# A change to a kernel

A Trainium2 kernel in Tile for eight cores. Each change is traced through the code before it is run; then its result is given, and at the end why.

## The inputs

From the reference program:

~~~python
kernel_name = 'mk_perceiver_d1_seqx_r4_9c2898'
~~~

The reference program's inputs, by name, type and shape, before any split over the cores:

~~~text
x: bfloat16 [16, 64, 1024]
ctx_4096: bfloat16 [16, 1024, 1024]
L0_xattn_x1_scale: bfloat16 [1]
L0_xattn_x1_zp: bfloat16 [1]
L0_xattn_x2_scale: bfloat16 [1]
L0_xattn_x2_zp: bfloat16 [1]
L0_attn_Wqkv: bfloat16 [1024, 1088]
L0_attn_Wo: bfloat16 [1024, 1024]
L0_ffn_weight: bfloat16 [1024, 1024]
L0_ffn_bias: bfloat16 [1024]
L0_ffn_gate_w: bfloat16 [8, 1024]
L0_ffn_in_channel_scale: bfloat16 [8, 1024]
L0_ffn_out_channel_scale: bfloat16 [8, 1024]
~~~

## The kernel

This version passes the check below.

~~~python
import numpy as np
import ml_dtypes
import concourse.tile as tile
from concourse import mybir
from concourse.libnrt import PhysicalAddress, get_dma_mask_from_physical, logical_to_physical_core_id
F32 = mybir.dt.float32
BF = mybir.dt.bfloat16
HF = mybir.dt.float16
ALU = mybir.AluOpType
ACT = mybir.ActivationFunctionType
AX = mybir.AxisListType
ENG = mybir.EngineType
NEG = -1e30
EPS = 1e-5
MAGIC = 1024.0
def input_shard_spec():
    ax = ("core_a", "core_b", "hbm")
    return {"x": (ax, None, None), "ctx_4096": (ax, None, None), "L0_ffn_weight": (ax, None)}
def _consts():
    bf = ml_dtypes.bfloat16
    r = np.arange(64)
    mB = np.where(r[None, :] > r[:, None], NEG, 0.0)
    slopes = 2.0 ** (-0.25 * (np.arange(32) + 1.0))
    def pad(m):
        o = np.zeros((128, m.shape[1]))
        o[:m.shape[0]] = m
        return o
    dd = np.concatenate([np.eye(64), np.eye(64)], axis=1)
    bl = np.concatenate([dd, np.ones((3, 128))])
    tl = np.concatenate([dd, np.tile(np.tile(r, 2)[None, :], (3, 1))])
    main = np.concatenate([np.eye(128), pad(mB), pad(mB.T), pad(bl), pad(tl)], axis=1).astype(bf)
    def split3(v):
        v = v.astype(np.float64)
        hi = v.astype(bf)
        r1 = v - hi.astype(np.float64)
        lo = r1.astype(bf)
        return np.stack([hi, lo, (r1 - lo.astype(np.float64)).astype(bf)])
    order = [hb * 4 + j for j in range(4) for hb in range(8)]
    sB = split3((slopes[order][:, None] * r[None, :]).reshape(-1))
    sT = split3(np.repeat(slopes[order], 64))
    rows = np.concatenate([sB, sT], axis=1).astype(bf)
    return main, rows
def kernel(tc, ins, outs):
    nc = tc.nc
    V, S, G, T = nc.vector, nc.scalar, nc.gpsimd, nc.tensor
    out = outs[0]
    x_d, ctx_d = ins["x"], ins["ctx_4096"]
    wqkv_d, wo_d = ins["L0_attn_Wqkv"], ins["L0_attn_Wo"]
    w_d, bias_d, gw_d = ins["L0_ffn_weight"], ins["L0_ffn_bias"], ins["L0_ffn_gate_w"]
    ics_d, ocs_d = ins["L0_ffn_in_channel_scale"], ins["L0_ffn_out_channel_scale"]
    main_np, rows_np = _consts()
    main_d = nc.inline_tensor(main_np, name="k_main")
    rows_d = nc.inline_tensor(rows_np, name="k_rows")
    with tc.tile_pool(name="sb", bufs=1) as sb, \
         tc.tile_pool(name="ps", bufs=1, space=tile.bass.MemoryType.PSUM) as ps:
        def bank(i, shape, dt=F32):
            return ps.tile(shape, dt, tag=f"bank{i}", name=f"bank{i}")
        def st(shape, dt, name):
            return sb.tile(shape, dt, name=name)
        S.preload_act_table_set("natural_log_exp_and_others")
        def load(q, o, i):
            return q.dma_start(out=o, in_=i)
        x_sb = st([128, 1024], BF, "x_sb")
        sc = st([128, 4], BF, "sc")
        main = st([128, 512], BF, "main")
        wsh = st([128, 1024], BF, "wsh")
        wqkv = st([128, 8, 1088], BF, "wqkv")
        wo = st([128, 8, 1024], BF, "wo")
        bias = st([128, 1024], BF, "bias")
        NCH, CW = 4, 256
        ctx = [st([128, 2, 8, CW], BF, f"ctx{c}") for c in range(NCH)]
        snames = ["L0_xattn_x1_scale", "L0_xattn_x1_zp", "L0_xattn_x2_scale", "L0_xattn_x2_zp"]
        pieces = [(c, k0, b) for c in range(NCH) for k0 in (0, 4) for b in range(2)]
        def load_piece(c, k0, b):
            load(nc.sync, ctx[c][:, b, k0:k0 + 4],
                 ctx_d[b, k0 * 128:(k0 + 4) * 128, c * CW:(c + 1) * CW].rearrange("(kt p) n -> p kt n", p=128))
        load(nc.sync, x_sb[:], x_d[:, :, :].rearrange("b s d -> (b s) d"))
        load(nc.gpsimd, sc[:, 1:2], ins[snames[1]][:].partition_broadcast(128))
        for i in (2, 3, 0):
            load(nc.scalar, sc[:, i:i + 1], ins[snames[i]][:].partition_broadcast(128))
        for p in pieces:
            load_piece(*p)
        for i in range(2):
            load(nc.sync, wqkv[:, 2 * i:2 * i + 2], wqkv_d[i * 256:(i + 1) * 256, :].rearrange("(kt p) n -> p kt n", p=128))
        load(nc.sync, wsh[:], w_d[:, :])
        woS = st([128, 1024], BF, "woS")
        pid = nc.sync.partition_id()
        load(nc.sync, woS[:], wo_d[:, :].rearrange("(g blk d) n -> blk g d n", g=4, blk=8)[tile.bass.ds(pid, 1)].rearrange("a g d n -> (a g) d n"))
        for i in range(2, 4):
            load(nc.sync, wqkv[:, 2 * i:2 * i + 2], wqkv_d[i * 256:(i + 1) * 256, :].rearrange("(kt p) n -> p kt n", p=128))
        wo_v = wo_d[:, :].rearrange("(g blk d) n -> g d blk n", g=4, blk=8)
        for g in range(4):
            load(nc.sync, wo[g * 32:(g + 1) * 32], wo_v[g])
        load(nc.sync, bias[:], bias_d[:].partition_broadcast(128))
        cB = st([67, 32, 64], BF, "cB")
        cT = st([67, 32, 64], BF, "cT")
        load(nc.gpsimd, main[:, 0:128], main_d[:, 0:128])
        load(nc.gpsimd, main[:, 128:512], main_d[:, 128:512])
        load(nc.gpsimd, cB[64:67].rearrange("p a b -> p (a b)"), rows_d[:, 0:2048])
        load(nc.gpsimd, cT[64:67].rearrange("p a b -> p (a b)"), rows_d[:, 2048:4096])
        gw = st([8, 1024], BF, "gw")
        load(nc.gpsimd, gw[:], gw_d[:, :])
        ics = st([8, 1024], BF, "ics")
        load(nc.gpsimd, ics[:], ics_d[:, :])
        ocs = st([8, 1024], BF, "ocs")
        load(nc.gpsimd, ocs[:], ocs_d[:, :])
        ident = main[:, 0:128]
        blh = main[0:67, 256:384]
        tlh = main[0:67, 384:512]
        epst = st([128, 1], F32, "epst")
        vz = st([128, 2, 33], BF, "vz")
        scf = st([128, 4], F32, "scf")
        s1, z1, s2, z2 = (scf[:, i:i + 1] for i in range(4))
        der = st([128, 8], F32, "der")
        inv1, inv2, zm1, zm2, s12, nsz = (der[:, i:i + 1] for i in range(6))
        bn1 = st([128, 2, 6], F32, "bn1")
        bn2 = st([128, 4, 6], F32, "bn2")
        mv1 = st([128, 2], F32, "mv1")
        mv2 = st([128, 2], F32, "mv2")
        lr1 = st([128, 2], F32, "lr1")
        lr2 = st([128, 2], F32, "lr2")
        ab = st([128, 2], F32, "ab")
        qa = st([128, 1024], HF, "qa")
        q1c = st([128, 1024], HF, "q1c")
        rs = st([128, 2], F32, "rs")
        identh = st([128, 128], HF, "identh")
        q1T = st([128, 8, 128], HF, "q1T")
        xb = st([128, 1024], F32, "xb")
        x1 = st([128, 1024], F32, "x1")
        gwT = st([128, 8, 8], BF, "gwT")
        wmine = st([128, 1024], BF, "wmine")
        wall = st([128, 8, 1024], BF, "wall")
        wbmine = st([128, 16], BF, "wbmine")
        wball = st([128, 8, 16], BF, "wball")
        every = st([128, 8, 1024], BF, "every")
        mine = st([128, 1024], BF, "mine")
        xn = st([128, 1024], BF, "xn2")
        xT = st([128, 8, 128], BF, "xT2")
        nmr = st([128, 1], F32, "nmr")
        wk4 = st([128, 8, 4, 32], BF, "wk4")
        qT = st([128, 8, 128], BF, "qT")
        kT = st([128, 128], BF, "kT")
        nm = st([128, 32], BF, "nm")
        mxS = st([128, 128], BF, "mxS")
        PT = st([128, 4, 8, 64], BF, "PT")
        rd = st([128, 4, 8], F32, "rd")
        av = st([128, 4, 8, 32], BF, "av")
        aT = st([128, 8, 128], BF, "aT")
        wbf = st([128, 1], F32, "wbf")
        x1m = st([128, 1024], BF, "x1m")
        onesb = st([128, 1], BF, "onesb")
        def rstd(lr, var, **kw):
            S.activation(lr[:, 0:1], var, ACT.Ln, bias=epst[:], **kw)
            S.activation(lr[:, 1:2], lr[:, 0:1], ACT.Exp, scale=-0.5)
            return lr[:, 1:2]
        def piece_ap(i):
            c, k0, b = pieces[i]
            raw = ctx[c][:, b, k0:k0 + 4]
            return raw, raw.bitcast(HF)
        def qscale(i, eng):
            raw, qf = piece_ap(i)
            if eng is not S:
                eng.tensor_scalar(qf, raw, inv2, zm2, ALU.mult, ALU.add)
            else:
                S.activation(qf, raw, ACT.Identity, bias=zm2, scale=inv2)
        def qclip(i):
            _, qf = piece_ap(i)
            V.tensor_scalar(qf, qf, MAGIC, MAGIC + 255.0, ALU.max, ALU.min)
        def filler(n, o):
            for _ in range(n):
                T.matmul(o, lhsT=ident, rhs=main[:, 0:256], start=True, stop=True, skip_group_check=True)
        def s1_mm(c, k0):
            for kt in range(k0, k0 + 4):
                for b in range(2):
                    T.matmul(acc[c][b * 64:(b + 1) * 64], lhsT=q1T[:, kt, b * 64:(b + 1) * 64], rhs=ctx[c][:, b, kt].bitcast(HF),
                             start=kt == 0, stop=kt == 7)
        def evac1(c):
            sl = slice(c * CW, (c + 1) * CW)
            V.scalar_tensor_tensor(x1[:, sl], acc[c][:], s12, xb[:, sl], ALU.mult, ALU.add)
            V.bn_stats(bn2[:, c], x1[:, sl])
        with tc.manual_schedule(engines={ENG.PE, ENG.Activation, ENG.DVE}), \
             tc.collective(replica_groups=[list(range(8))], shared_outs=[wball[:], wall[:], every[:]], sems=6) as cc:
            with tc.manual_schedule(engines={ENG.Pool}):
                V.memset(epst[:], EPS)
                G.memset(onesb[:], 1.0)
                V.memset(vz[:], 0.0)
                V.memset(vz[0:64, 0, 32:33], 1.0)
                V.memset(vz[64:128, 1, 32:33], 1.0)
                for i in range(2):
                    V.bn_stats(bn1[:, i], x_sb[:, i * 512:(i + 1) * 512])
                V.bn_aggr(mv1[:], bn1[:])
                m1, r1 = mv1[:, 0:1], rstd(lr1, mv1[:, 1:2])
                V.tensor_copy(scf[:, 2:4], sc[:, 2:4])
                V.reciprocal(inv2, s2)
                V.tensor_scalar(zm2, z2, MAGIC, None, ALU.add)
                qscale(0, V)
                qscale(1, S)
                V.tensor_copy(scf[:, 0:2], sc[:, 0:2])
                V.reciprocal(inv1, s1)
                V.tensor_scalar(zm1, z1, MAGIC, None, ALU.add)
                qclip(0)
                V.tensor_tensor(ab[:, 0:1], r1, inv1, ALU.mult)
                V.tensor_tensor(s12, s1, s2, ALU.mult)
                V.scalar_tensor_tensor(ab[:, 1:2], ab[:, 0:1], m1, zm1, ALU.mult, ALU.subtract)
                V.scalar_tensor_tensor(nsz, s12, -1.0, zm2, ALU.mult, ALU.mult)
                V.tensor_scalar(qa[:], x_sb[:], ab[:, 0:1], ab[:, 1:2], ALU.mult, ALU.subtract)
                qscale(2, S)
                qscale(3, G)
                V.tensor_copy(identh[:], ident)
                V.tensor_scalar(qa[:], qa[:], MAGIC, MAGIC + 255.0, ALU.max, ALU.min)
                qclip(1)
                V.tensor_scalar(q1c[:], qa[:], zm1, None, ALU.subtract)
                qt = bank(4, [128, 8, 128], HF)
                for kt in range(8):
                    T.transpose(qt[:, kt], q1c[:, kt * 128:(kt + 1) * 128], identh[:])
                qscale(4, V)
                qclip(2)
                qscale(5, S)
                qclip(4)
                S.copy(q1T[:, 0:4], qt[:, 0:4])
                V.tensor_copy(q1T[:, 4:8], qt[:, 4:8])
                ones = st([128, 1], HF, "ones")
                G.memset(ones[:], 1.0)
                rsp = bank(5, [128, 1])
                fb = bank(7, [128, 256])
                acc = [bank(c, [128, CW]) for c in range(NCH)]
                qclip(3)
                qscale(7, G)
                qscale(6, S)
                s1_mm(0, 0)
                for kt in range(8):
                    T.matmul(rsp[:], lhsT=q1T[:, kt], rhs=ones[:], start=kt == 0, stop=kt == 7)
                qscale(8, V)
                qclip(5)
                V.tensor_tensor(rs[:, 1:2], rsp[:], nsz, ALU.mult)
                onef = st([128, 1], F32, "onef")
                V.memset(onef[:], 1.0)
                for c in range(4):
                    sl = slice(c * 256, c * 256 + 256)
                    G.tensor_scalar(xb[:, sl], x_sb[:, sl], onef[:], rs[:, 1:2], ALU.mult, ALU.add)
                s1_mm(0, 4)
                filler(2, fb[:])
                qscale(9, S)
                qclip(8)
                qclip(6)
                qclip(7)
                s1_mm(1, 0)
                filler(2, fb[:])
                qscale(10, S)
                qclip(9)
                evac1(0)
                s1_mm(1, 4)
                filler(2, fb[:])
                qscale(11, G)
                qscale(12, S)
                qscale(13, S)
                qclip(10)
                evac1(1)
                s1_mm(2, 0)
                filler(2, fb[:])
                qclip(12)
                qclip(11)
                s1_mm(2, 4)
                filler(2, fb[:])
                qscale(14, V)
                qclip(13)
                qclip(14)
                s1_mm(3, 0)
                qscale(15, V)
                qclip(15)
                filler(1, fb[:])
                s1_mm(3, 4)
                evac1(2)
                evac1(3)
                G.tensor_copy(cB[0:64], main[0:64, 128:192].unsqueeze(1).to_broadcast([64, 32, 64]))
                G.tensor_copy(cT[0:64], main[0:64, 192:256].unsqueeze(1).to_broadcast([64, 32, 64]))
            sB = []
            for j in range(4):
                s = bank(4 + j, [128, 8, 64])
                T.matmul(s[:], lhsT=blh, rhs=cB[:, j * 8:(j + 1) * 8], start=True, stop=False, skip_group_check=True)
                sB.append(s)
            kv = bank(1, [128, 512])
            V.bn_aggr(mv2[:], bn2[:])
            m2, r2 = mv2[:, 0:1], rstd(lr2, mv2[:, 1:2])
            V.scalar_tensor_tensor(nmr[:], m2, -1.0, r2, ALU.mult, ALU.mult)
            V.tensor_scalar(xn[:, 0:512], x1[:, 0:512], m2, r2, ALU.subtract, ALU.mult)
            S.activation(xn[:, 512:768], x1[:, 512:768], ACT.Identity, bias=nmr[:], scale=r2)
            V.tensor_scalar(xn[:, 768:1024], x1[:, 768:1024], m2, r2, ALU.subtract, ALU.mult)
            tpa = bank(0, [128, 8, 128], BF)
            fk = kv[:, 192:448]
            filler(2, fk)
            tpw = bank(2, [128, 8, 128], BF)
            for ht in range(8):
                T.transpose(tpw[:, ht], wsh[:, ht * 128:(ht + 1) * 128], ident)
            tpg = bank(3, [128, 8, 8], BF)
            for kt in range(8):
                T.transpose(tpg[:, kt], gw[:, kt * 128:(kt + 1) * 128], ident[0:8, 0:8])
            filler(4, fk)
            for kt in range(8):
                T.transpose(tpa[:, kt], xn[:, kt * 128:(kt + 1) * 128], ident)
                if kt == 3:
                    filler(1, fk)
            S.copy(gwT[:], tpg[:])
            S.activation(wmine[:, 0:1024], tpw[:].rearrange("p a b -> p (a b)"), ACT.Sign)
            V.tensor_copy(xT[:, 0:4], tpa[:, 0:4])
            V.tensor_copy(xT[:, 4:8], tpa[:, 4:8])
            filler(3, fk)
            S.activation(woS[:], woS[:], ACT.Identity, scale=-1.0 / 1024.0, accum_out=wbf[:])
            S.activation(wbmine[:], wbf[:].to_broadcast([128, 16]), ACT.Copy)
            inc = cc.remote_dma_broadcast_einops(
                wball[:], wbmine[:],
                remote_sem=cc.sems[0], repeat="R p f -> S p R f")
            cc.wait_inc(cc.sems[0], inc, acquire=[wball[:]])
            inc = cc.remote_dma_broadcast_einops(
                wall[:], wmine[:],
                remote_sem=cc.sems[5], repeat="R p f -> S p R f")
            cc.wait_inc(cc.sems[5], inc, acquire=[wall[:]])
            for i in range(4):
                wk_ins = G.tensor_copy(wk4[:, 2 * i:2 * i + 2], wqkv[:, 2 * i:2 * i + 2, 1024:1056].unsqueeze(2).to_broadcast([128, 2, 4, 32]))
            qp = [bank(2, [128, 4, 128]), bank(3, [128, 4, 128])]
            for kt in range(8):
                f, l = kt == 0, kt == 7
                T.matmul(kv[:, 0:128], lhsT=wk4[:, kt].rearrange("p a b -> p (a b)"), rhs=xT[:, kt], start=f, stop=l, skip_group_check=True)
                for m in (4, 5, 6, 7, 0, 1, 2, 3):
                    T.matmul(qp[m // 4][:, m % 4], lhsT=wqkv[:, kt, m * 128:(m + 1) * 128], rhs=xT[:, kt],
                             start=f and m % 4 == 0, stop=l, skip_group_check=True)
                T.matmul(kv[:, 128:160], lhsT=xT[:, kt], rhs=wqkv[:, kt, 1056:1088], start=False, stop=l, skip_group_check=True)
            S.activation(kT[:], kv[:, 0:128], ACT.Copy, scale=32.0 ** -0.5)
            S.copy(qT[:, 4:8], qp[1][:])
            V.tensor_copy(qT[:, 0:4], qp[0][:])
            for b in range(2):
                bp = slice(b * 64, (b + 1) * 64)
                S.copy(vz[bp, b, 0:32], kv[bp, 128:160])
            sT = [bank(j, [128, 8, 64]) for j in range(4)]
            def sT_const(j):
                T.matmul(sT[j][:], lhsT=tlh, rhs=cT[:, j * 8:(j + 1) * 8], start=True, stop=False, skip_group_check=True)
            filler(5, sT[0][:, 0:4])
            sT_const(0)
            for hb in range(8):
                for j in range(4):
                    for b in range(2):
                        jp, bq = slice(32 * j, 32 * j + 32), slice(64 * b, 64 * b + 64)
                        T.matmul(sB[j][bq, hb], lhsT=qT[jp, hb, bq], rhs=kT[jp, bq], start=False, stop=hb == 7,
                                 skip_group_check=True, tile_position=(32 * j, 64 * b))
            for j in range(1, 4):
                sT_const(j)
            def sT_qk(j):
                for b in range(2):
                    jp, bq = slice(32 * j, 32 * j + 32), slice(64 * b, 64 * b + 64)
                    T.matmul(sT[j][bq], lhsT=kT[jp, bq], rhs=qT[jp, :, bq], start=False, stop=False,
                             skip_group_check=True, tile_position=(32 * j, 64 * b))
            mp, pv = [None] * 4, [None] * 4
            def vmax(j):
                V.tensor_reduce(nm[:, j * 8:(j + 1) * 8], sB[j][:], AX.X, ALU.max, negate=True)
            def mx_T(j):
                mp[j] = bank(4 + j, [128, 128], BF)
                T.transpose(mp[j][32 * j:32 * j + 8, :], nm[:, j * 8:(j + 1) * 8], ident)
            def mx_copy(j, eng):
                p8 = slice(32 * j, 32 * j + 8)
                (S.copy if eng is S else V.tensor_copy)(mxS[p8, :], mp[j][p8, :])
            def sel(j):
                p8 = slice(32 * j, 32 * j + 8)
                for hb in range(8):
                    for b in range(2):
                        bq = slice(64 * b, 64 * b + 64)
                        T.matmul(sT[j][bq, hb], lhsT=ident[p8, 32 * j + hb:32 * j + hb + 1].to_broadcast([8, 64]), rhs=mxS[p8, bq],
                                 start=False, stop=hb == 7, skip_group_check=True, tile_position=(32 * j, 64 * b))
            def exp(j):
                S.activation(PT[:, j], sT[j][:], ACT.Exp)
            def PV(j):
                pv[j] = bank(4 + j, [128, 8, 33]) if j else pv4[:, 0:264].rearrange("p (a b) -> p a b", b=33)
                for hb in range(8):
                    for b in range(2):
                        T.matmul(pv[j][b * 64:(b + 1) * 64, hb], lhsT=PT[:, j, hb], rhs=vz[:, b], start=True, stop=True, skip_group_check=True)
            def norm(j):
                V.reciprocal(rd[:, j], pv[j][:, :, 32])
                V.tensor_tensor(av[:, j].rearrange("p (h g) d -> p g h d", h=2),
                                pv[j][:, :, 0:32].rearrange("p (g h) d -> p g h d", h=2),
                                rd[:, j].rearrange("p (g h) -> p g h", h=2).unsqueeze(3).to_broadcast([128, 4, 2, 32]), ALU.mult)
            def a_T(j):
                for half in range(2):
                    T.transpose(tpx[:, 4 * half + j], av[:, j, half * 4:half * 4 + 4].rearrange("p a b -> p (a b)"), ident)
            def a_copy(j, eng):
                (S.copy if eng is S else V.tensor_copy)(aT[:, j:j + 5:4], tpx[:, j:j + 5:4])
            opb = [None] * 4
            def Wo(c, j):
                if j == 0:
                    opb[c] = bank(c, [128, 2, 128])
                for blk in (j, j + 4):
                    for i in range(2):
                        T.matmul(opb[c][:, i], lhsT=wo[:, blk, (2 * c + i) * 128:(2 * c + i + 1) * 128], rhs=aT[:, blk],
                                 start=blk == 0 and i == 0, stop=False, skip_group_check=True)
            def mean(j):
                for blk in (j, j + 4):
                    T.matmul(mo[:], lhsT=aT[:, blk], rhs=wball[:, blk, 0:1], start=blk == 0, stop=blk == 7)
            def x1_T(c):
                for i in range(2):
                    T.matmul(opb[c][:, i], lhsT=x1m[:, (2 * c + i) * 128:(2 * c + i + 1) * 128], rhs=ident,
                             start=False, stop=True, skip_group_check=True)
            vmax(0)
            vmax(1)
            mx_T(0)
            mx_copy(0, S)
            for j in range(4):
                sT_qk(j)
            vmax(2)
            vmax(3)
            mx_T(1)
            mx_copy(1, S)
            sel(0)
            exp(0)
            pv4 = bank(4, [128, 512])
            def pf(n):
                for _ in range(n):
                    T.matmul(pv4[:], lhsT=ident, rhs=main[:], start=True, stop=True, skip_group_check=True)
            mx_T(2)
            mx_copy(2, V)
            sel(1)
            exp(1)
            pf(1)
            mx_T(3)
            mx_copy(3, V)
            PV(0)
            norm(0)
            sel(2)
            exp(2)
            sel(3)
            exp(3)
            PV(1)
            norm(1)
            tpx = bank(4, [128, 8, 128], BF)
            a_T(0)
            a_copy(0, S)
            PV(2)
            norm(2)
            Wo(0, 0)
            Wo(1, 0)
            PV(3)
            norm(3)
            a_T(1)
            a_copy(1, S)
            Wo(2, 0)
            Wo(3, 0)
            a_T(2)
            a_copy(2, S)
            for c in range(4):
                Wo(c, 1)
            a_T(3)
            a_copy(3, S)
            for c in range(4):
                Wo(c, 2)
            mo = bank(5, [128, 1])
            cm = st([128, 1], F32, "cm")
            for j in range(4):
                mean(j)
            V.tensor_tensor(cm[:], mo[:], m2, ALU.subtract)
            for c in range(4):
                sl = slice(c * 256, c * 256 + 256)
                V.tensor_scalar(x1m[:, sl], x1[:, sl], cm[:], None, ALU.add)
            x3T = st([128, 8, 128], BF, "x3T")
            sqT = st([128, 8, 128], BF, "sqT")
            Wo(0, 3)
            Wo(1, 3)
            Wo(2, 3)
            x1_T(0)
            x1_T(1)
            Wo(3, 3)
            x1_T(2)
            x1_T(3)
            lg = bank(6, [128, 8])
            ss = bank(7, [128, 1])
            def logit(c):
                for kt in (2 * c, 2 * c + 1):
                    T.matmul(lg[:], lhsT=x3T[:, kt], rhs=gwT[:, kt], start=kt == 0, stop=kt == 7)
            def sumsq(c):
                for kt in (2 * c, 2 * c + 1):
                    T.matmul(ss[:], lhsT=sqT[:, kt], rhs=onesb[:, 0:1], start=kt == 0, stop=kt == 3)
            for c in range(4):
                k2 = slice(2 * c, 2 * c + 2)
                if c % 2 == 0:
                    V.tensor_copy(x3T[:, k2], opb[c][:])
                else:
                    S.copy(x3T[:, k2], opb[c][:])
            for c in range(4):
                k2 = slice(2 * c, 2 * c + 2)
                if c % 2 == 0:
                    V.tensor_tensor(sqT[:, k2], x3T[:, k2], x3T[:, k2], ALU.mult)
                elif c == 1:
                    G.tensor_tensor(sqT[:, k2], x3T[:, k2], x3T[:, k2], ALU.mult)
                else:
                    S.activation(sqT[:, k2], x3T[:, k2], ACT.Square)
            x2t = bank(5, [128, 8, 128], BF)
            ff = bank(4, [128, 256])
            logit(0)
            logit(1)
            filler(2, ff[:])
            logit(2)
            logit(3)
            filler(1, ff[:])
            sumsq(0)
            sumsq(2)
            filler(1, ff[:])
            sumsq(3)
            sumsq(1)
            for kt in range(8):
                T.transpose(x2t[:, kt], x3T[:, kt], ident)
            lr3 = st([128, 2], F32, "lr3")
            r3 = rstd(lr3, ss[:], scale=1.0 / 1024.0)
            nmx = st([128, 2], F32, "nmx")
            V.tensor_reduce(nmx[:, 0:1], lg[:], AX.X, ALU.max, negate=True)
            lgs = st([128, 8], F32, "lgs")
            V.tensor_scalar(lgs[:], lg[:], nmx[:, 0:1], None, ALU.add)
            E_ = st([128, 8], BF, "E_")
            filler(3, ff[:])
            Z = st([128, 4], F32, "Z")
            S.activation(E_[:], lgs[:], ACT.Exp, scale=r3, accum_out=Z[:, 0:1])
            x2b = st([128, 1024], F32, "x2b")
            def resid(half):
                sl = slice(half * 512, half * 512 + 512)
                V.scalar_tensor_tensor(x2b[:, sl], x2t[:, half * 4:half * 4 + 4].rearrange("p a b -> p (a b)"), cm[:], bias[:, sl],
                                       ALU.subtract, ALU.add)
            resid(0)
            rp = bank(3, [8, 128], BF)
            T.transpose(rp[:], E_[:], ident)
            filler(2, ff[:])
            ET = st([8, 128], BF, "ET")
            V.tensor_copy(ET[:], rp[:])
            V.reciprocal(Z[:, 1:2], Z[:, 0:1])
            G.tensor_scalar(Z[:, 3:4], r3, Z[:, 1:2], Z[:, 1:2], ALU.mult, ALU.mult)
            xsT = st([128, 8, 128], BF, "xsT")
            isp = [bank(0, [128, 4, 128]), bank(1, [128, 4, 128])]
            for half in range(2):
                for k4 in range(4):
                    kt = half * 4 + k4
                    T.matmul(isp[half][:, k4], lhsT=ics[:, kt * 128:(kt + 1) * 128], rhs=ET[:], start=True, stop=True)
                for q in range(2):
                    V.tensor_tensor(xsT[:, half * 4 + 2 * q:half * 4 + 2 * q + 2], isp[half][:, 2 * q:2 * q + 2],
                                    x3T[:, half * 4 + 2 * q:half * 4 + 2 * q + 2], ALU.mult)
            resid(1)
            osc = st([128, 1024], F32, "osc")
            def oscale(half):
                sl = slice(half * 512, half * 512 + 512)
                osp = bank(2 if half == 0 else 3, [128, 512])
                T.matmul(osp[:], lhsT=ET[:], rhs=ocs[:, sl], start=True, stop=True)
                S.activation(osc[:, sl], osp[:], ACT.Copy, scale=Z[:, 3:4])
            tmp = st([128, 1024], F32, "tmp")
            for c in range(4):
                sl = slice(c * 256, c * 256 + 256)
                y = bank((6, 7, 0, 1)[c], [128, 2, 128])
                for kt in range(8):
                    if c == 0 and kt in (0, 2):
                        oscale(kt // 2)
                    T.matmul(y[:], lhsT=xsT[:, kt], rhs=wall[:, 2 * c:2 * c + 2, kt * 128:(kt + 1) * 128], start=kt == 0, stop=kt == 7)
                V.tensor_tensor(tmp[:, sl], y[:].rearrange("p a b -> p (a b)"), osc[:, sl], ALU.mult)
                V.tensor_tensor(mine[:, sl], tmp[:, sl], x2b[:, sl], ALU.add)
            outv = out[:, :, :].rearrange("(r b) s d -> (b s) r d", r=8)
            for arm in tc.SwitchCoreId([ENG.Pool, ENG.SP], n=128):
                rank = arm.logical % 8
                root = PhysicalAddress.from_phys(
                    logical_to_physical_core_id(arm.logical - rank, arm.node_id_4), node_id=arm.node_id_4)
                if rank == 0:
                    cc.wait_entry_barrier(synchronizes=[every[:]])
                    for c in range(4):
                        sl = slice(c * 256, c * 256 + 256)
                        mask = 0
                        tot = 0
                        for r in range(1, 8):
                            ph = logical_to_physical_core_id(arm.logical + r, arm.node_id_4)
                            tot += bin(get_dma_mask_from_physical(ph, int(arm) % 128)).count("1")
                        nc.sync.dma_start(out=outv[:, 0, sl], in_=mine[:, sl])
                        cc.wait_inc(cc.sems[1 + c], tot, acquire=[every[:, :, sl]])
                        nc.sync.dma_start(out=outv[:, 1:8, sl], in_=every[:, 1:8, sl])
                else:
                    m = get_dma_mask_from_physical(int(arm) % 128, root.phys)
                    for c in range(4):
                        sl = slice(c * 256, c * 256 + 256)
                        cc.remote_dma(every[:, rank, sl], mine[:, sl], remote_sem=cc.sems[1 + c],
                                      pid=root.pnc, routing_id=root.rid, dma_engine_mask=m)
~~~

## The check

Each version is built for the chip and then run in the instruction-level simulator with its race detector on. The run must end, and the outputs must be finite and agree with the reference within bounds. A version can fail by a data race, a semaphore race, a deadlock, NaN or inf, wrong values, a read of memory that it has not written, or a refusal by the build. The simulator fills memory that was never written with NaN and refuses most reads of bytes that still belong to an earlier tile. Tile gives a tile its slot at its first write; tiles of one tag take their slots in the order in which the code first writes them, while other ready work may be reordered; a deadlock over slots is found when the kernel is built.

## Change 1, to the kernel above

~~~diff
--- before.py
+++ after.py
@@ -28,7 +28,8 @@
     dd = np.concatenate([np.eye(64), np.eye(64)], axis=1)
     bl = np.concatenate([dd, np.ones((3, 128))])
     tl = np.concatenate([dd, np.tile(np.tile(r, 2)[None, :], (3, 1))])
-    main = np.concatenate([np.eye(128), pad(mB), pad(mB.T), pad(bl), pad(tl)], axis=1).astype(bf)
+    bones = np.kron(np.eye(2), np.ones((64, 64)))
+    main = np.concatenate([np.eye(128), pad(mB), pad(mB.T), pad(bl), pad(tl), bones, dd.T], axis=1).astype(bf)
     def split3(v):
         v = v.astype(np.float64)
         hi = v.astype(bf)
@@ -62,7 +63,7 @@
             return q.dma_start(out=o, in_=i)
         x_sb = st([128, 1024], BF, "x_sb")
         sc = st([128, 4], BF, "sc")
-        main = st([128, 512], BF, "main")
+        main = st([128, 704], BF, "main")
         wsh = st([128, 1024], BF, "wsh")
         wqkv = st([128, 8, 1088], BF, "wqkv")
         wo = st([128, 8, 1024], BF, "wo")
@@ -95,7 +96,7 @@
         cB = st([67, 32, 64], BF, "cB")
         cT = st([67, 32, 64], BF, "cT")
         load(nc.gpsimd, main[:, 0:128], main_d[:, 0:128])
-        load(nc.gpsimd, main[:, 128:512], main_d[:, 128:512])
+        load(nc.gpsimd, main[:, 128:704], main_d[:, 128:704])
         load(nc.gpsimd, cB[64:67].rearrange("p a b -> p (a b)"), rows_d[:, 0:2048])
         load(nc.gpsimd, cT[64:67].rearrange("p a b -> p (a b)"), rows_d[:, 2048:4096])
         gw = st([8, 1024], BF, "gw")
@@ -107,6 +108,8 @@
         ident = main[:, 0:128]
         blh = main[0:67, 256:384]
         tlh = main[0:67, 384:512]
+        bones = main[:, 512:640]
+        dd = main[:, 640:704]
         epst = st([128, 1], F32, "epst")
         vz = st([128, 2, 33], BF, "vz")
         scf = st([128, 4], F32, "scf")
@@ -141,7 +144,7 @@
         qT = st([128, 8, 128], BF, "qT")
         kT = st([128, 128], BF, "kT")
         nm = st([128, 32], BF, "nm")
-        mxS = st([128, 128], BF, "mxS")
+        dg = st([128, 4, 8, 64], BF, "dg")
         PT = st([128, 4, 8, 64], BF, "PT")
         rd = st([128, 4, 8], F32, "rd")
         av = st([128, 4, 8, 32], BF, "av")
@@ -349,22 +352,14 @@
                     jp, bq = slice(32 * j, 32 * j + 32), slice(64 * b, 64 * b + 64)
                     T.matmul(sT[j][bq], lhsT=kT[jp, bq], rhs=qT[jp, :, bq], start=False, stop=False,
                              skip_group_check=True, tile_position=(32 * j, 64 * b))
-            mp, pv = [None] * 4, [None] * 4
+            pv = [None] * 4
             def vmax(j):
                 V.tensor_reduce(nm[:, j * 8:(j + 1) * 8], sB[j][:], AX.X, ALU.max, negate=True)
-            def mx_T(j):
-                mp[j] = bank(4 + j, [128, 128], BF)
-                T.transpose(mp[j][32 * j:32 * j + 8, :], nm[:, j * 8:(j + 1) * 8], ident)
-            def mx_copy(j, eng):
-                p8 = slice(32 * j, 32 * j + 8)
-                (S.copy if eng is S else V.tensor_copy)(mxS[p8, :], mp[j][p8, :])
-            def sel(j):
-                p8 = slice(32 * j, 32 * j + 8)
-                for hb in range(8):
-                    for b in range(2):
-                        bq = slice(64 * b, 64 * b + 64)
-                        T.matmul(sT[j][bq, hb], lhsT=ident[p8, 32 * j + hb:32 * j + hb + 1].to_broadcast([8, 64]), rhs=mxS[p8, bq],
-                                 start=False, stop=hb == 7, skip_group_check=True, tile_position=(32 * j, 64 * b))
+            def diag(j):
+                V.tensor_tensor(dg[:, j], dd.unsqueeze(1).to_broadcast([128, 8, 64]),
+                                nm[:, j * 8:(j + 1) * 8].unsqueeze(2).to_broadcast([128, 8, 64]), ALU.mult)
+            def sub_max(j):
+                T.matmul(sT[j][:], lhsT=bones, rhs=dg[:, j], start=False, stop=True, skip_group_check=True)
             def exp(j):
                 S.activation(PT[:, j], sT[j][:], ACT.Exp)
             def PV(j):
@@ -382,10 +377,7 @@
                     T.transpose(tpx[:, 4 * half + j], av[:, j, half * 4:half * 4 + 4].rearrange("p a b -> p (a b)"), ident)
             def a_copy(j, eng):
                 (S.copy if eng is S else V.tensor_copy)(aT[:, j:j + 5:4], tpx[:, j:j + 5:4])
-            opb = [None] * 4
             def Wo(c, j):
-                if j == 0:
-                    opb[c] = bank(c, [128, 2, 128])
                 for blk in (j, j + 4):
                     for i in range(2):
                         T.matmul(opb[c][:, i], lhsT=wo[:, blk, (2 * c + i) * 128:(2 * c + i + 1) * 128], rhs=aT[:, blk],
@@ -397,46 +389,34 @@
                 for i in range(2):
                     T.matmul(opb[c][:, i], lhsT=x1m[:, (2 * c + i) * 128:(2 * c + i + 1) * 128], rhs=ident,
                              start=False, stop=True, skip_group_check=True)
-            vmax(0)
-            vmax(1)
-            mx_T(0)
-            mx_copy(0, S)
             for j in range(4):
-                sT_qk(j)
-            vmax(2)
-            vmax(3)
-            mx_T(1)
-            mx_copy(1, S)
-            sel(0)
-            exp(0)
-            pv4 = bank(4, [128, 512])
-            def pf(n):
-                for _ in range(n):
-                    T.matmul(pv4[:], lhsT=ident, rhs=main[:], start=True, stop=True, skip_group_check=True)
-            mx_T(2)
-            mx_copy(2, V)
-            sel(1)
-            exp(1)
-            pf(1)
-            mx_T(3)
-            mx_copy(3, V)
-            PV(0)
+                vmax(j)
+                diag(j)
+                if j == 0:
+                    for i in range(4):
+                        sT_qk(i)
+                    pv4 = bank(4, [128, 512])
+                    def pf(n):
+                        for _ in range(n):
+                            T.matmul(pv4[:], lhsT=ident, rhs=main[:, 0:512], start=True, stop=True, skip_group_check=True)
+                pf(1)
+                sub_max(j)
+                exp(j)
+                if j in (1, 2):
+                    PV(j - 1)
             norm(0)
-            sel(2)
-            exp(2)
-            sel(3)
-            exp(3)
-            PV(1)
+            PV(2)
             norm(1)
-            tpx = bank(4, [128, 8, 128], BF)
+            tpx = bank(0, [128, 8, 128], BF)
+            opb = [bank((4, 1, 2, 3)[c], [128, 2, 128]) for c in range(4)]
             a_T(0)
             a_copy(0, S)
-            PV(2)
             norm(2)
+            filler(1, opb[1][:])
+            PV(3)
+            norm(3)
             Wo(0, 0)
             Wo(1, 0)
-            PV(3)
-            norm(3)
             a_T(1)
             a_copy(1, S)
             Wo(2, 0)
~~~

### Trace

1. The diff, in order.
 - `_consts`: `main` gains `bones` (128x128) and `dd.T` (128x64).
 - SBUF `main` becomes `[128, 704]`, and the second load covers 128:704.
 - New views are `bones = main[:, 512:640]` and `dd = main[:, 640:704]`.
 - `mxS` is replaced by `dg` `[128, 4, 8, 64]` BF.
 - `mx_T`, `mx_copy` and `sel` are replaced by `diag` (DVE) and `sub_max` (one PE matmul into `sT[j]`, bank j).
 - `opb` moves out of `Wo`, onto banks 4, 1, 2, 3. `tpx` moves from bank 4 to bank 0.
 - The softmax sequence becomes a loop holding `vmax`, `diag`, `pf(1)`, `sub_max`, `exp` and, for j in (1, 2), `PV(j - 1)`.
 - `norm(0)` now stands after the loop. `filler(1, opb[1][:])` is added.

2. Constants. The widths are 128+64+64+128+128 = 512, then 640, then 704. In `_consts`, `dd` is 64x128, so `dd.T` has 128 rows like the rest. The loads 0:128 and 128:704 cover every column, so `bones` and `dd` are written before use. `pf` now reads `main[:, 0:512]`, which keeps 512 output columns, one 2 KiB bank.

3. Space. SBUF growth is 384 B for `main` plus 4096 B for `dg`, less 256 B for `mxS`: 4224 B. The large tiles are `ctx` 32 KiB, `wqkv` 17 KiB, and `wo`, `wall` and `every` 16 KiB each. With the roughly forty tiles of 2 to 4 KiB, the total is near 180 KiB. That is well under the roughly 208 KiB usable.

4. Does the new max subtraction compute the same thing? `dg[p, j, hb, r] = dd[p, r] * nm[p, 8j+hb]`, nonzero only where p mod 64 = r. `bones[p, m]` is 1 when p and m share a 64-block. Output `[m, hb, r]` is therefore `nm[64*b(m)+r, 8j+hb]`, the negated max of query r in block b. The removed `sel` added the same value through `ident` and `mxS`. `nm` is finite, because the diagonal key is never masked, so the zeros of `dd` yield zeros. Both DVE inputs are bf16 in SBUF from partition 0, and K = 128 with 512 columns is legal. This part holds.

5. Accumulation in `sT[j]`. `sT_const(j)` opens with `start=True` over all 128 partitions. `sT_qk(j)` and `sub_max(j)` use `start=False` and add. At j = 0 all four `sT_qk` are issued before any `sub_max`. `exp(j)` reads after `sub_max(j)` by Tile's dependency on `sT[j]`. Closed.

6. Can the slots deadlock? PE, ACT and DVE are manually scheduled in code order.
 - Bank 4 goes `sB[0]` (last reader `vmax(0)`), `pv4`, `opb[0]` (first write `Wo(0, 0)`, after `norm(0)` is issued), then `ff` after the `x3T` copy.
 - Bank 5 goes `sB[1]`, `pv[1]` at j = 2 after `vmax(1)`, then `mo` after `norm(1)`.
 - Bank 0 goes `sT[0]` (`exp(0)`), `tpx`, then `isp[0]` after `a_copy(3)`.
 - Banks 1, 2 and 3 pass from `sT` to `opb` after their `exp`. Banks 6 and 7 pass to `pv[2]` and `pv[3]` after `vmax(2)` and `vmax(3)`.
 Every release is issued earlier in code than the write that needs it, so no cycle appears.

7. `filler(1, opb[1][:])` writes 256 columns into `[128, 2, 128]`. The count matches, and a 2-D `rhs` against a 3-D output already occurs in `filler(5, sT[0][:, 0:4])`. The later `Wo(1, 0)` starts with blk 0, i 0, `start=True`. The Trainium skill's PSUM page says that clears the written-bits of the whole bank over the quadrants written, so i = 1 without the flag overwrites the filler. Harmless.

8. The remaining filler is `pf(1)` inside the loop: does it touch anything live? `pv4` is one tile, `[128, 512]`, and `PV(0)` uses `pv4[:, 0:264].rearrange(...)` as `pv[0]`. PE trips by hand:
 - j = 0: `sT_qk(0..3)`, `pf(1)` writes `pv4[:, 0:512]`, `sub_max(0)`.
 - j = 1: `pf(1)`, `sub_max(1)`, `PV(0)` writes columns 0:264 with the attention sums.
 - j = 2: `pf(1)` writes `pv4[:]` with `start=True`, then `sub_max(2)`, then `PV(1)` into bank 5.
 - j = 3: `pf(1)` writes `pv4[:]` again, then `sub_max(3)`.
 Only after that does the code call `norm(0)`.

9. Is there any read of `pv[0]` between `PV(0)` and the j = 2 `pf(1)`? The loop body has none; `norm(0)` is its only reader and stands at outer indentation. In the old order `pf(1)` came before `PV(0)`, and `norm(0)` followed directly. Tile orders the writes and the read as coded, all on one tile, so there is no race. Matmuls also complete in program order, as the skill's TensorE page states. `norm(0)` therefore reads what the j = 3 `pf` left.

10. What are those bytes? `pf` computes `ident.T @ main[:, 0:512]`, which is `main` itself. `V.reciprocal(rd[:, 0], pv[0][:, :, 32])` reads columns 32, 65, 98, 131, 164, 197, 230 and 263. Column 32 of `main` is a column of the identity: 1 at partition 32 and exactly 0 on the other 127 partitions. The reciprocal of 0 is inf. `norm(0)` then multiplies `pv[0][:, 0, 0:32]`, mostly zeros, by inf, which gives NaN in `av[:, 0]`.

11. Does the NaN survive? `a_T(0)` moves `av[:, 0]` through the PE into `tpx`, `a_copy(0, S)` puts it in `aT`, and `Wo(c, 0)` contracts over it for all four c. `opb` then feeds `x3T`, the logits and the output. Nothing clamps it.

12. Weighing. Constants, arithmetic, slots and shapes close. The overwrite of `pv4` by `pf(1)` at j = 2 and j = 3, before `norm(0)`, occurs on every schedule. Its first visible effect should be inf in `rd[:, 0]`, then NaN in `av`, ahead of any comparison of finite values. The forecast is a failure by NaN or inf.

Verdict before the run: it produces NaN or inf (chance of passing: 2 in 100).

### Result

The version produced NaN or inf.

~~~text
concourse.bass_interp.WorkerFailure: Worker process crashed during simulation: 1 (exit code 1), 2 (exit code 1), 3 (exit code 1), 4 (exit code 1), 5 (exit code 1), 6 (exit code 1), 7 (exit code 1), 8 (exit code 1)
Worker 1 raised bass_rust.NonfiniteError: rd_193 has 28640 nonfinite elements, 87.40234375%
(The other workers' errors are in this exception's `raised`, and on stderr.)
~~~

## Trying a fix

Steps 8 to 10 found it: `rd_193` is `rd`, written by `norm(0)`. Its eight columns of `main` hold 129 nonzeros among 1024 values; 895/1024 is the message's 87.40234375%, and 28640 is 32 times 895. No `pf` may follow `PV(0)` before `norm(0)`.

~~~diff
--- before.py
+++ after.py
@@ -400,5 +400,6 @@
                         for _ in range(n):
                             T.matmul(pv4[:], lhsT=ident, rhs=main[:, 0:512], start=True, stop=True, skip_group_check=True)
-                pf(1)
+                if j < 2:
+                    pf(1)
                 sub_max(j)
                 exp(j)
~~~

The last `pf(1)` is now the one at j = 1, ahead of `PV(0)` in PE order, so bank 4 keeps the attention sums until `norm(0)`. The loop order, `diag` and `sub_max` stay. Two dropped matmuls add no slot or dependency. What remains is a fault hidden behind the NaN, in the new bank hand-over of `tpx` and `opb` or in the sums; the recount of both shows none. Chance of passing: 93 in 100.

The patched version passed the check.

The run confirms that dropping `pf(1)` at j = 2 and j = 3 cures the fault; no chip ran the patched version. It gives up two fillers, so that part of the change is smaller. "No `pf` may follow `PV(0)` before `norm(0)`" holds for `pf` as written, which covers all 512 columns. `PV(0)` uses only `pv4[:, 0:264]`, so a filler kept to columns 264:512 would spare it. Calling `norm(0)` right after `PV(0)` is another place to mend.

## Why change 1 failed

The rule is in the code: a filler may not write columns whose result is unread. `pv[0]` is only a view of `pv4`, so a full-width `pf` takes its columns too. In the first kernel `pf(1)` preceded `PV(0)`, and `norm(0)` followed directly.

On a chip the result would be wrong too: matmuls complete in program order and the flagged one overwrites, by the Trainium skill's TensorE and PSUM pages. No chip run was made.

The trace in hindsight. The forecast was right. Steps 8 to 10 decided it: the full-bank `pf` after `PV(0)`, no reader before `norm(0)`, and zeros of `main` under the reciprocal. Step 10 worked out only column 32, with 127 zeros; the other seven columns of step 10 hold the remaining 768 of the 895.

Step 3 is false in "roughly forty tiles of 2 to 4 KiB": there are 31, 22 of 2 KiB and 9 of 4 KiB, 80 KiB together. With 97 KiB of large tiles and the small ones, "near 180 KiB" still holds. The patched version keeps the constants, `dg`, `sub_max`, bank order and `filler(1, opb[1][:])`, so its pass supports the conclusions of steps 2 to 7.

To carry over. When filler matmuls are moved into a loop, compare the columns they write with every view of the same PSUM tile, and check on each later trip whether a result placed there is still waiting for its reader.
